# A change to a kernel

A Trainium2 kernel in raw Bass for eight cores. Each change is traced through the code before it is run; then its result is given, and at the end why.

## The inputs

From the reference program:

~~~python
kernel_name = 'mk_conv_preact_d2_conv_nhwc256_80073b'
_drawn_inputs = setup_inputs
def setup_inputs(seed: int = 0):
    np.random.seed(seed)
    _w = jnp.asarray
    def _rec_inputs():
        import jax
        import jax.numpy as jnp
        _gk = jax.random.key(seed)
        x = -0.000125 + 0.9999 * jax.random.normal(jax.random.fold_in(_gk, 1), (8, 128, 128, 256), jnp.float32)
        return x
    x = _rec_inputs()
    def _L0_conv_setup():
        import jax, jax.numpy as jnp
        import numpy as np
        B, H, W, C = (8, 128, 128, 256)
        key = jax.random.key(seed)
        k1, k2 = jax.random.split(key)
        x = jax.random.normal(k1, (B, H, W, C), dtype=jnp.float32)
        gamma = jax.random.normal(k2, (), dtype=jnp.float32)
        return {'x': x, 'gamma': gamma}
    _L0_conv_all = _L0_conv_setup()
    _L0_conv_in = {k: v for k, v in _L0_conv_all.items() if k in ('gamma', )}
    del _L0_conv_all
    def _L1_conv_setup():
        import jax, jax.numpy as jnp
        import numpy as np
        B, H, W, C = (32, 64, 64, 256)
        CROP = 48
        ITER_N = 5
        def _conv2d_same(y, w, b):
            out = jax.lax.conv_general_dilated(y, w, window_strides=(1, 1), padding='SAME', dimension_numbers=('NHWC', 'HWIO', 'NHWC'))
            return out + b
        key = jax.random.key(seed)
        k0, k1, k2 = jax.random.split(key, 3)
        x = jax.random.normal(k0, (B, H, W, C), dtype=jnp.float32)
        w1 = jax.random.normal(k1, (3, 3, C, C), dtype=jnp.float32) * 0.02
        b1 = jnp.zeros((C,), dtype=jnp.float32)
        w2 = jax.random.normal(k2, (3, 3, C, C), dtype=jnp.float32) * 0.02
        b2 = jnp.zeros((C,), dtype=jnp.float32)
        return {'x': x, 'w1': w1, 'b1': b1, 'w2': w2, 'b2': b2}
    _L1_conv_all = _L1_conv_setup()
    _L1_conv_in = {k: v for k, v in _L1_conv_all.items() if k in ('w1', 'b1', 'w2', 'b2', )}
    del _L1_conv_all
    return {
        "x": x,
        "L0_conv_gamma": _L0_conv_in["gamma"],
        "L1_conv_w1": _L1_conv_in["w1"],
        "L1_conv_b1": _L1_conv_in["b1"],
        "L1_conv_w2": _L1_conv_in["w2"],
        "L1_conv_b2": _L1_conv_in["b2"],
    }
def setup_inputs(seed=0):
    import zlib
    import numpy as np
    out = dict(_drawn_inputs(seed))
    spreads = {'L1_conv_b1': (0.0, 0.8), 'L1_conv_b2': (0.0, 0.3)}
    factors = {'L1_conv_w1': 200.0, 'L1_conv_w2': 8.0}
    for name, (base, spread) in spreads.items():
        noise = np.random.default_rng([zlib.crc32(name.encode()), seed]).standard_normal(out[name].shape)
        drawn = base * np.exp(spread * noise) if base else spread * noise
        out[name] = jnp.asarray(drawn.astype(out[name].dtype))
    for name, factor in factors.items():
        out[name] = (out[name] * factor).astype(out[name].dtype)
    return out
~~~

## The kernel

This version passes the check below. Parts that the changes do not touch are left out, as marked.

~~~python
import concourse.bass as bass
from concourse import mybir
from contextlib import ExitStack
f32 = mybir.dt.float32
f16 = mybir.dt.float16
ALU = mybir.AluOpType
ACT = mybir.ActivationFunctionType
AX = mybir.AxisListType
CORES = 8
H, W_, C = 128, 128, 256
N = H * W_
P = 128
KB = C // P
GN = C // 32
NG = C // GN
EPS = 1e-5
CROP = 48
CR0 = (H - CROP) // 2
M = CROP * CROP
NJ = M // C
MAXNEG = -3.0e38
NT = W_
CT = 8
AG = 4
GROUPS = NT // AG
HL = 4
H_AHEAD, L_AHEAD = 3, 2
CROP_CHUNKS = list(range(CR0 // CT, (CR0 + CROP) // CT))
OTHER_CHUNKS = [c for c in range(NT // CT) if c not in CROP_CHUNKS]
CHUNK_ORDER = [0, 5, 1, 6, 2, 7, 3, 8, 4, 9, 11, 10, 12, 13, 14, 15]
GROUP_ORDER = [c * (CT // AG) + i for c in CHUNK_ORDER for i in range(CT // AG)]
LOADS = [(g * AG, AG) for g in GROUP_ORDER[:4]] + [(c * CT, CT) for c in CHUNK_ORDER[2:]]
LOAD_OF = [0, 1, 2, 3] + [2 + g // 2 for g in range(4, GROUPS)]
CROP_GROUPS = [g for g in range(GROUPS) if GROUP_ORDER[g] * AG // CT in CROP_CHUNKS]
RING_PAIRS = [GROUP_ORDER[g] * (AG // 2) + i for g in range(GROUPS - HL, GROUPS) for i in range(AG // 2)]
OTHER_PAIRS = [c * (CT // 2) + i for c in OTHER_CHUNKS for i in range(CT // 2) if c * (CT // 2) + i not in RING_PAIRS]
CROP_PAIRS = [c * (CT // 2) + i for c in CROP_CHUNKS for i in range(CT // 2)]
DVE_SUMS = tuple(g for g in range(GROUPS) if (g * 9) // 16 != (g * 9 + 9) // 16 and g < 28)
PE_SUMS = tuple(g for g in range(GROUPS) if g not in DVE_SUMS)
FOLD_AFTER = 28
QUADRANT = 32
UNIT_ROWS = 9
UNITS = [(r, min(UNIT_ROWS, CROP - r)) for r in range(0, CROP, UNIT_ROWS)]
CROPMM = [(u, m) for u in range(len(UNITS)) for m in range(KB)]
CB = 3
TP_BANKS = ("TP0", "TP1")
GRAM_BANKS, CROP_BANKS, COV_BANKS = TP_BANKS + ("G0", "G1"), TP_BANKS + ("MAT",), TP_BANKS + ("ROW",)
MAX_BANKS = GRAM_BANKS + ("COL",)
ROOT_BANKS = TP_BANKS + ("ROW", "MAT")
CHAIN = [("asm", "RRRRRR", GRAM_BANKS), ("rank", "RRTT", MAX_BANKS), ("max", "TT", MAX_BANKS), ("sw", "E", TP_BANKS),
         ("crop", "EEE", CROP_BANKS), ("cov", "EE", TP_BANKS), ("casm", "EE", COV_BANKS), ("norm", "TTT", ROOT_BANKS)]
CHAIN += [(f"n{i}", "TTT", ROOT_BANKS) for i in range(6)] + [(f"v{i}", "TTE" if i < 3 else "TE", ROOT_BANKS) for i in range(4)]
CHAIN += [("w1", "EE", ROOT_BANKS), ("w2", "EE", ROOT_BANKS), ("gate", "EE", ROOT_BANKS), ("last", "EE", ROOT_BANKS)]
def steps_of(chain):
    n, plan, kinds = 0, {}, {"R": 0, "T": 0, "E": 0}
    for stage, kinds_here, _ in chain:
        plan[stage] = []
        for kind in kinds_here:
            plan[stage].append((n, kind, kinds[kind]))
            n, kinds[kind] = n + 1, kinds[kind] + 1
    assert kinds["R"] == len(RING_PAIRS) and kinds["T"] == len(OTHER_PAIRS), kinds
    return plan, kinds["E"]
STEPS, EARLY = steps_of(CHAIN)
ALL_STEPS = [step for stage, *_ in CHAIN for step in STEPS[stage]]
def banks_of(chain):
    used, bank_of, before = {}, [], []
    for stage, _, banks in chain:
        for n, _, _ in STEPS[stage]:
            bank = min(banks, key=lambda b: used.get(b, -1))
            bank_of.append(bank)
            before.append(used.get(bank))
            used[bank] = n
    return bank_of, before
BANK_OF, BANK_BEFORE = banks_of(CHAIN)
LAST_R, LAST_T = (max(i for stage in ("asm", "rank", "max") for _, k, i in STEPS[stage] if k == kind) for kind in "RT")
EARLY_PAIRS = (RING_PAIRS + OTHER_PAIRS)[:EARLY]
LATE_PAIRS = CROP_PAIRS + (RING_PAIRS + OTHER_PAIRS)[EARLY:]
WARM_UP = 24
OBANKS = 6
DVE_EARLY = 4
POOL_EARLY = EARLY - DVE_EARLY
LATE_STORES = [2] * ((len(LATE_PAIRS) - 2) // 2) + [1, 1]
def filling(**steps):
    def fill(stage):
        for n, kind, i in STEPS[stage]:
            if kind in steps:
                steps[kind](n, i)
    return fill
def build(nc, x, gamma, w1, b1, w2, b2, out):
    x_rows = x.rearrange("b h w c -> (b h) w c")
    out_rows = out.rearrange("b h w c -> (b h) w c")
    tap1, tap2 = [w[1, 1, :, :].rearrange("(k p) n -> p k n", p=P) for w in (w1, w2)]
    ctx = ExitStack()
    with ctx:
        def sb(name, shape, dt=f32):
            return ctx.enter_context(nc.sbuf_tensor(name, shape, dt))
        def sem(name):
            return ctx.enter_context(nc.semaphore(name))
        xs = sb("xs", [P, NT, C])
        parts = sb("parts", [P, KB * NJ * 2 * C], f16)
        hl = parts[:, 0:HL * AG * 2 * C].rearrange("p (s t c) -> p s t c", s=HL, t=AG)
        ghl = parts[:, :].rearrange("p (k j a c) -> p k j a c", k=KB, j=NJ, a=2)
        accp, accd = sb("accp", [P, AG * C]), sb("accd", [P, AG * C])
        e0, e1 = sb("e0", [P, 2 * C]), sb("e1", [P, 3 * P])
        dgm = sb("dgm", [P, KB, 2, P])
        ident, onesf = sb("ident", [P, P]), sb("onesf", [P, P])
        ident16 = sb("ident16", [P, P], f16)
        ident2 = sb("ident2", [P, 2, P])
        ones16, share = sb("ones16", [P, QUADRANT], f16), sb("share", [P, P])
        i15 = sb("i15", [P, KB, C])
        mask = sb("mask", [P, KB, NG])
        nhalf, half = sb("nhalf", [P, KB]), sb("half", [P, 1])
        vecol = sb("vecol", [P, KB])
        w1c, w2c = sb("w1c", [P, KB, C]), sb("w2c", [P, KB, C])
        b1c, b2c = sb("b1c", [P, KB]), sb("b2c", [P, KB])
        gam = sb("gam", [P, 1])
        gst, gst1 = sb("gst", [P, 2, NG]), sb("gst1", [P, 2, NG])
        sqm, ve = sb("sqm", [P, NG]), sb("ve", [P, NG])
        dgr = sb("dgr", [P, KB, P])
        nm_row, s_row, ns_row = sb("nm_row", [P, C]), sb("s_row", [P, C]), sb("ns_row", [P, C])
        bz_row, beta, unused = sb("bz_row", [P, C]), sb("beta", [P, C]), sb("unused", [P, C])
        alpha = sb("alpha", [P, C])
        c0 = sb("c0", [P, NG])
        picks = sb("picks", [P, 2, KB, NG])
        mcol, nmcol, shcol, r0col = (sb(n, [P, KB]) for n in ("mcol", "nmcol", "shcol", "r0col"))
# ... lines 126 to 131 left out
        scores_v, V_v, Q_v = (sb(n, [P, KB, C + 1]) for n in ("scores", "V", "Q"))
        scores, V, Q = (m[:, :, 0:C] for m in (scores_v, V_v, Q_v))
        Sc, dgW = (sb(n, [P, KB, C]) for n in ("Sc", "dgW"))
        g32 = sb("g32", [P, CB, UNIT_ROWS * CROP])
        gsum = sb("gsum", [P, KB, C])
        td, trs, tr, itr, trm, sq, ss = (sb(n, [P, 2]) for n in (
            "td", "trs", "tr", "itr", "trm", "sq", "ss"))
        A_v = accp[:, 0:KB * (C + 1)].rearrange("p (k c) -> p k c", k=KB)
# ... lines 140 to 144 left out
        def bank(name):
            return ctx.enter_context(nc.psum_tensor(name, [P, 2 * C], f32))
        G0, G1, ROW, MAT, COL, X0 = (bank(n) for n in ("G0", "G1", "ROW", "MAT", "COL", "X0"))
        TP = [bank(f"TP{i}") for i in range(2)]
# ... lines 149 to 153 left out
        C_H, C_Z, C_TR, C_V = 0, 2, 4, 8
        x_in = [sem(f"x_in{i}") for i in range(len(LOADS))]
        weights_in, small_in = sem("weights_in"), sem("small_in")
        pool_const, dve_const = sem("pool_const"), sem("dve_const")
        h_done, l_done, gram_read = sem("h_done"), sem("l_done"), sem("gram_read")
        accd_done = sem("accd_done")
        t_done, hT_done, lT_done = sem("t_done"), sem("hT_done"), sem("lT_done")
        r_done, r_copied = sem("r_done"), sem("r_copied")
# ... lines 162 to 165 left out
        column_moved = sem("column_moved")
        o_done, late_done = sem("o_done"), sem("late_done")
        stored_late, stored_early = sem("stored_late"), sem("stored_early")
        t16_done, t16_copied = sem("t16_done"), sem("t16_copied")
        early_ps, early_done = sem("early_ps"), sem("early_done")
        scaled_pool, shifted_pool = sem("scaled_pool"), sem("shifted_pool")
        scaled_dve, shifted_dve = sem("scaled_dve"), sem("shifted_dve")
# ... lines 173 to 177 left out
        def groups(row):
            return row.rearrange("p (g d) -> p g d", d=GN)
        def spread(cols):
            return cols.rearrange("p (g a) -> p g a", a=1).broadcast_to([P, NG, GN])
        def diag_blocks(k):
            blocks = (e0, e1)[k][:, :].rearrange("p (b c) -> p b c", c=P)
            return blocks[:, 1:3, :] if k else blocks[:, 0:3:2, :]
        def both_rows(row):
            return row[:, :].rearrange("p (a c) -> p a c", a=1).broadcast_to([P, 2, C])
        def split_x(q):
            both = xs[:, 2 * q:2 * q + 2, :].bitcast(f16)
            return both[:, :, 0:C], both[:, :, C:2 * C]
        def ns_bank(i, product, m, columns):
            return ns_ring[(2 * (2 * i + product) + m) % 3][:, 0:columns]
        def part(k, a):
            return xs[:, :, :].bitcast(f16)[:, :, (2 * a + k) * P:(2 * a + k + 1) * P]
        def parts_read(g):
            before = sum(c <= g for c in CROP_GROUPS)
            return (t16_done, before * (AG // 2)) if g in CROP_GROUPS else (gram_read, g + 1 - before)
        def group_x(g):
            t0 = GROUP_ORDER[g] * AG
            return xs[:, t0:t0 + AG, :]
        @block.sync
        def _(sp):
            for i, (t0, n) in enumerate(LOADS):
                sp.dma_start(xs[:, t0:t0 + n, :], x_rows[:, t0:t0 + n, :]).then_inc(x_in[i], 16)
                if i == 7:
                    sp.dma_start(w1c[:, :, :], tap1).then_inc(weights_in, 16)
                    sp.dma_start(w2c[:, :, :], tap2).then_inc(weights_in, 16)
                    sp.dma_start(b1c[:, :], b1.rearrange("(k p) -> p k", p=P),
                                 allow_slow_non_contiguous=True).then_inc(small_in, 16)
                    sp.dma_start(b2c[:, :], b2.rearrange("(k p) -> p k", p=P),
                                 allow_slow_non_contiguous=True).then_inc(small_in, 16)
                    sp.dma_start(gam[:, :], gamma.rearrange("(a n) -> a n", a=1).broadcast_to([P, 1])).then_inc(small_in, 16)
            done = 0
            for n in LATE_STORES:
                done += n
                sp.wait_ge(late_done, done)
                t0 = 2 * LATE_PAIRS[done - n]
                sp.dma_start(out_rows[:, t0:t0 + 2 * n, :], xs[:, t0:t0 + 2 * n, :]).then_inc(stored_late, 16)
            sp.wait_ge(stored_late, 16 * len(LATE_STORES))
            sp.wait_ge(stored_early, 16 * (EARLY // 2))
        @block.gpsimd
        def _(pool):
            g = nc.gpsimd
            g.memset(ident[:, :], 0.0)
            g.memset(ones16[:, :], 1.0)
            g.memset(share[:, :], 1.0 / QUADRANT)
            g.memset(onesf[:, :], 1.0)
            g.memset(mask[:, :, :], 1.0)
            g.memset(nhalf[:, :], -0.5)
            g.memset(half[:, :], 0.5).then_inc(pool_const, 1)
            pool.wait_ge(pool_const, 1)
            g.affine_select(out=ident[:, :], in_=ident[:, :], compare_op=ALU.not_equal, fill=1.0, base=0,
                            pattern=[[-1, P]], channel_multiplier=1).then_inc(pool_const, 1)
            g.affine_select(out=mask[:, :, :], in_=mask[:, :, :], compare_op=ALU.is_ge, fill=0.0, base=0,
                            pattern=[[P, KB], [-GN, NG]], channel_multiplier=1).then_inc(pool_const, 1)
            pool.wait_ge(pool_const, 3)
            g.affine_select(out=mask[:, :, :], in_=mask[:, :, :], compare_op=ALU.is_ge, fill=0.0, base=GN - 1,
                            pattern=[[-P, KB], [GN, NG]], channel_multiplier=-1).then_inc(pool_const, 1)
            pool.wait_ge(e["ve"], 1)
            g.tensor_tensor(r0col[:, :], vecol[:, :], nhalf[:, :], ALU.pow).then_inc(e["r0"], 1)
            pool.wait_ge(e["wsph"], 1)
            g.tensor_tensor(wsp[:, :, 1, :], Wm[:, :, :], wsp[:, :, 0, :], ALU.subtract).then_inc(e["wsp"], 1)
            pool.wait_ge(e["ve1"], 1)
            g.tensor_tensor(r1col[:, :], vecol[:, :], nhalf[:, :], ALU.pow).then_inc(e["r1"], 1)
            pool.wait_ge(e["trm"], 1)
            g.tensor_tensor(sq[:, 0:1], trm[:, 0:1], half[:, :], ALU.pow).then_inc(e["sq"], 1)
            for i, P_next in enumerate((scores_v, V_v)):
                pool.wait_ge(mat_act, 3 * i + 1)
                pool.wait_ge(mat_dve, 3 * i + 1)
                g.tensor_copy(P_next[:, :, C:C + 1], Q_v[:, :, C:C + 1]).then_inc(column_moved, 1)
            pool.wait_ge(e["beta"], 1)
            for i, q in enumerate(EARLY_PAIRS[:POOL_EARLY]):
                pool.wait_ge(early_done, i + 1)
                dst = xs[:, 2 * q:2 * q + 2, :]
                g.tensor_tensor(dst, dst, both_rows(alpha), ALU.mult).then_inc(scaled_pool, 1)
                pool.wait_ge(scaled_pool, i + 1)
                g.tensor_tensor(dst, dst, both_rows(beta), ALU.add).then_inc(shifted_pool, 1)
        @block.scalar
        def _(act):
            copy = lambda o, i: nc.scalar.activation(o, i, ACT.Copy)
            def t_step(n, i):
                q = OTHER_PAIRS[i]
                act.wait_ge(t_done, i + 1)
                copy(split_x(q)[0], step_banks[BANK_OF[n]][:, :].rearrange("p (t c) -> p t c", t=2)).then_inc(hT_done, 1)
            def e_step(n, i):
                q = EARLY_PAIRS[i]
                act.wait_ge(early_ps, i + 1)
                copy(xs[:, 2 * q:2 * q + 2, :], step_banks[BANK_OF[n]][:, :].rearrange("p (t c) -> p t c", t=2)).then_inc(early_done, 1)
            def r_step(n, i):
                t0 = 2 * RING_PAIRS[i]
                act.wait_ge(r_done, i + 1)
                copy(xs[:, t0:t0 + 2, :].bitcast(f16),
                     step_banks[BANK_OF[n]][:, :].bitcast(f16).rearrange("p (t c) -> p t c", t=2)).then_inc(r_copied, 1)
            fill = filling(R=r_step, T=t_step, E=e_step)
            def crop_t(gr):
                if gr not in CROP_GROUPS:
                    return
                act.wait_ge(l_done, gr + 1)
                if gr in DVE_SUMS:
                    act.wait_ge(accd_done, DVE_SUMS.index(gr) + 2)
                for j in range(AG // 2):
                    i = CROP_GROUPS.index(gr) * (AG // 2) + j
                    t0 = GROUP_ORDER[gr] * AG + 2 * j
                    act.wait_ge(t16_done, i + 1)
                    copy(xs[:, t0:t0 + 2, :].bitcast(f16),
                         TP[i % 2][:, :].bitcast(f16).rearrange("p (t c) -> p t c", t=2)).then_inc(t16_copied, 1)
            for gr in range(GROUPS):
                act.wait_ge(x_in[LOAD_OF[gr]], 16)
                if gr >= HL:
                    act.wait_ge(*parts_read(gr - HL))
                copy(hl[:, gr % HL, :, 0:C], group_x(gr)).then_inc(h_done, 1)
                crop_t(gr - H_AHEAD)
            for gr in range(GROUPS - H_AHEAD, GROUPS):
                crop_t(gr)
            act.wait_ge(e["psum_done"], 1)
            copy(accp[:, 0:2 * C], ROW[:, :]).then_inc(e["psum_read"], 1)
            act.wait_ge(e["gram"], 1)
            copy(e0[:, :], G0[:, :]).then_inc(e["e0"], 1)
            act.wait_ge(l_done, GROUPS)
            act.wait_ge(e["fold_d"], 1)
            fill("asm")
# ... lines 301 to 333 left out
            for i, P_next in enumerate((P1m, P2m, P3m)):
# ... lines 335 to 339 left out
                for m in range(KB):
                    act.wait_ge(mat_ps, 4 * i + 3 + m)
                    copy(P_next[:, m, :], ns_bank(i, 1, m, C)).then_inc(mat_act, 1)
                fill(f"n{2 * i + 1}")
            for st in ("v0", "v1", "v2", "v3", "w1"):
# ... lines 345 to 349 left out
            act.wait_ge(e["wfh"], 1)
            copy(wf[:, :, 0, :], V[:, :, :]).then_inc(e["wf"], 1)
            fill("last")
            for i in range(POOL_EARLY, EARLY, 2):
                act.wait_ge(shifted_dve, i - POOL_EARLY + 2)
                t0 = 2 * EARLY_PAIRS[i]
                act.dma_start(out_rows[:, t0:t0 + 4, :], xs[:, t0:t0 + 4, :]).then_inc(stored_early, 16)
            for i in range(0, POOL_EARLY, 2):
                act.wait_ge(shifted_pool, i + 2)
                t0 = 2 * EARLY_PAIRS[i]
                act.dma_start(out_rows[:, t0:t0 + 4, :], xs[:, t0:t0 + 4, :]).then_inc(stored_early, 16)
        @block.vector
        def _(dve):
            v = nc.vector
            tt, ts, stt, cp = v.tensor_tensor, v.tensor_scalar, v.scalar_tensor_tensor, v.tensor_copy
            links, turn = [0], [0]
            def link(ins):
                links[0] += 1
                ins.then_inc(link_sem, 1)
                dve.wait_ge(link_sem, links[0])
            def t_step(n, i):
                h, l = split_x(OTHER_PAIRS[i])
                dve.wait_ge(hT_done, i + 1)
                tt(l, step_banks[BANK_OF[n]][:, :].rearrange("p (t c) -> p t c", t=2), h, ALU.subtract).then_inc(lT_done, 1)
            fill = filling(T=t_step)
            def column(dst, per_group):
                pick = picks[:, turn[0]]
                turn[0] = 1 - turn[0]
                link(tt(pick, mask[:, :, :],
                        per_group.rearrange("p (a g) -> p a g", a=1).broadcast_to([P, KB, NG]), ALU.mult))
                return v.reduce_sum(dst, pick, AX.X)
            def row_to_column(col, row):
                return [v.tensor_tensor_reduce(out=unused[:, k * P:(k + 1) * P], in0=row[:, k * P:(k + 1) * P], in1=ident[:, :],
                                               scale=1.0, scalar=0.0, op0=ALU.mult, op1=ALU.add, accum_out=col[:, k:k + 1])
                        for k in range(KB)]
# ... lines 385 to 395 left out
            def whole():
                for k, piece in enumerate((e0, e1)):
                    last = tt(Sc[:, k, :], piece[:, 0:C], halves[k][:, 0:C], ALU.add)
                return last
# ... lines 400 to 409 left out
            for gr in range(GROUPS):
                x_g = group_x(gr)
                dve.wait_ge(h_done, gr + 1)
                if gr >= HL:
                    dve.wait_ge(*parts_read(gr - HL))
                tt(hl[:, gr % HL, :, C:2 * C], x_g, hl[:, gr % HL, :, 0:C], ALU.subtract).then_inc(l_done, 1)
                if gr in DVE_SUMS:
                    dve.wait_ge(x_in[LOAD_OF[gr]], 16)
                    dve.wait_ge(accd_done, DVE_SUMS.index(gr) + 1)
                    acc = accd[:, :].rearrange("p (t c) -> p t c", t=AG)
                    tt(acc, acc, x_g, ALU.add).then_inc(accd_done, 1)
                if gr == FOLD_AFTER:
                    dve.wait_ge(accd_done, len(DVE_SUMS) + 1)
                    link(tt(accd[:, 0:2 * C], accd[:, 0:2 * C], accd[:, 2 * C:4 * C], ALU.add))
                    tt(accd[:, 0:C], accd[:, 0:C], accd[:, C:2 * C], ALU.add).then_inc(e["fold_d"], 1)
            pieces("gram", ("e0", "e1", "u0", "u1"))
            for k in range(KB):
# ... lines 427 to 545 left out
            def vector_in(make):
                mv[0] += 1
                dve.wait_ge(mv_ps, mv[0])
                make(COL[:, C_V + KB * mv[0]:C_V + KB * (mv[0] + 1)]).then_inc(mv_in, 1)
            def plain(dst):
                return lambda ps: cp(vec[:, dst, :], ps)
            def by_t(dst, src):
                def make(ps):
                    link(ts(hid[:, 0, :], src, 1.5, None, ALU.mult))
                    return stt(out=vec[:, dst, :], in0=ps, scalar=-0.5, in1=hid[:, 0, :], op0=ALU.mult, op1=ALU.add)
                return make
# ... lines 557 to 604 left out
            link(tt(beta[:, :], alpha[:, :], bz_row[:, :], ALU.mult))
            tt(groups(beta[:, :]), groups(beta[:, :]), spread(c0[:, :]), ALU.add).then_inc(e["beta"], 1)
            fill("w2")
            fill("gate")
            dve.wait_ge(e["wf"], 1)
            dve.wait_ge(e["wfh"], 1)
            tt(wf[:, :, 1, :], V[:, :, :], wf[:, :, 0, :], ALU.subtract).then_inc(e["q"], 1)
            dve.wait_ge(e["beta"], 1)
            dve.wait_ge(early_done, EARLY)
            for i, q in enumerate(LATE_PAIRS):
                if i < DVE_EARLY:
                    dst = xs[:, 2 * EARLY_PAIRS[POOL_EARLY + i]:2 * EARLY_PAIRS[POOL_EARLY + i] + 2, :]
                    tt(dst, dst, both_rows(alpha), ALU.mult).then_inc(scaled_dve, 1)
                dve.wait_ge(o_done, i + 1)
                tt(xs[:, 2 * q:2 * q + 2, :], obanks[i % OBANKS][:, :].rearrange("p (t c) -> p t c", t=2),
                   both_rows(beta), ALU.add).then_inc(late_done, 1)
                if i < DVE_EARLY:
                    dve.wait_ge(scaled_dve, i + 1)
                    tt(dst, dst, both_rows(beta), ALU.add).then_inc(shifted_dve, 1)
        @block.tensor
        def _(pe):
            mm = nc.tensor.matmul
            def free_bank(n):
                before = BANK_BEFORE[n]
                if before is not None:
                    _, kind, i = ALL_STEPS[before]
                    pe.wait_ge(dict(R=r_copied, T=lT_done, E=early_done)[kind], i + 1)
                elif BANK_OF[n] in ("TP0", "TP1"):
                    pe.wait_ge(t16_copied, len(CROP_PAIRS))
            def t_step(n, i):
                q = OTHER_PAIRS[i]
                free_bank(n)
                for t in range(2):
                    for k in range(KB):
                        last = nc.tensor.transpose(step_banks[BANK_OF[n]][:, (KB * t + k) * P:(KB * t + k + 1) * P],
                                                   xs[:, 2 * q + t, k * P:(k + 1) * P], ident[:, :])
                last.then_inc(t_done, 1)
            def r_step(n, i):
                gr, j = GROUPS - HL + i // (AG // 2), i % (AG // 2)
                free_bank(n)
# ... lines 645 to 648 left out
                last.then_inc(r_done, 1)
            def product(ps, q, w):
                terms = [(a, k, b) for k in range(KB) for a, b in ((0, 0), (0, 1), (1, 0))]
                for t in range(2):
                    for j, (a, k, b) in enumerate(terms):
                        last = mm(ps[:, t * C:(t + 1) * C], part(k, a)[:, 2 * q + t, :], w[:, k, b, :],
                                  start=(j == 0), stop=(j + 1 == len(terms)))
                return last
            def e_step(n, i):
                free_bank(n)
                if i < len(RING_PAIRS):
                    pe.wait_ge(r_copied, i + 1)
                else:
                    pe.wait_ge(lT_done, i - len(RING_PAIRS) + 1)
                product(step_banks[BANK_OF[n]], EARLY_PAIRS[i], wsp).then_inc(early_ps, 1)
            fill = filling(R=r_step, T=t_step, E=e_step)
            def mat(ps, lhs, rhs, ready=lambda k: None):
                for k in range(KB):
                    ready(k)
                    last = [mm(ps[m], lhs[:, k, m * P:(m + 1) * P], rhs[:, k, :], start=(k == 0), stop=(k == KB - 1))
                            for m in range(KB)]
                return last
# ... lines 671 to 676 left out
            def row_of(ps, lhs, rhs):
                for k in range(KB):
                    last = mm(ps, lhs(k), rhs(k), start=(k == 0), stop=(k == KB - 1))
                return last
# ... lines 681 to 700 left out
            for gr in range(GROUPS):
                pe.wait_ge(l_done, gr + 1)
                if gr in PE_SUMS:
                    for t in range(AG):
                        last = mm(ROW[QUADRANT * t:QUADRANT * (t + 1), :], ones16[:, :], hl[:, gr % HL, t, :],
                                  start=(gr == PE_SUMS[0]), stop=(gr == PE_SUMS[-1]))
                    if gr == PE_SUMS[-1]:
                        last.then_inc(e["psum_done"], 1)
                for t in range(AG):
                    h = hl[:, gr % HL, t, :]
                    io = dict(start=(gr == 0 and t == 0), stop=(gr == GROUPS - 1 and t == AG - 1))
                    mm(G0[:, :], h[:, 0:P], h, **io)
                    last = mm(G1[:, 0:3 * P], h[:, P:C], h[:, P:2 * C], **io)
                if gr in CROP_GROUPS:
                    for j in range(AG // 2):
                        i = CROP_GROUPS.index(gr) * (AG // 2) + j
                        if i >= 2:
                            pe.wait_ge(t16_copied, i - 1)
                        ps = TP[i % 2][:, :].bitcast(f16)
                        for b in range(8):
                            last = nc.tensor.transpose(ps[:, b * P:(b + 1) * P],
                                                       hl[:, gr % HL, 2 * j + b // 4, (b % 4) * P:(b % 4 + 1) * P], ident16[:, :])
                        last.then_inc(t16_done, 1)
                else:
                    last.then_inc(gram_read if gr + 1 < GROUPS else e["gram"], 1)
            pe.wait_ge(e["fold_d"], 1)
            pe.wait_ge(e["psum_read"], 1)
            mm(ROW[:, 0:C], onesf[:, :], accd[:, 0:C], start=True, stop=False)
            mm(ROW[:, 0:C], share[:, :], accp[:, 0:C], start=False, stop=False)
            mm(ROW[:, 0:C], share[:, :], accp[:, C:2 * C], start=False, stop=True).then_inc(e["sums"], 1)
            transposed_pieces(("e0", "e1", "u0")).then_inc(e["S"], 1)
            pe.wait_ge(e["dgm"], 2)
# ... lines 733 to 745 left out
            def crop_product(i):
                u, m = CROPMM[i]
                row, rows = UNITS[u]
                ps = crop_banks[i % CB][:, 0:rows * CROP].rearrange("p (w h) -> p w h", h=rows)
                if i >= CB:
                    pe.wait_ge(g32_done, i - CB + 1)
                terms = [(k, w, a) for k in range(KB) for w, a in ((0, 0), (1, 0), (0, 1))]
                for j, (k, w, a) in enumerate(terms):
                    src = part(k, a)[:, CR0:CR0 + CROP, CR0 + row:CR0 + row + rows]
                    last = mm(ps, wsp[:, k, w, m * P:(m + 1) * P], src, start=(j == 0), stop=(j + 1 == len(terms)))
                last.then_inc(crop_ps, 1)
            pe.wait_ge(e["wsp"], 1)
            pe.wait_ge(t16_copied, len(CROP_PAIRS))
            fill("sw")
            pe.wait_ge(e["Q"], 1)
            row_of(MAT[:, 0:C], lambda k: onesf[:, :], lambda k: Q[:, k, :]).then_inc(e["qrow"], 1)
            crop_product(0)
            pe.wait_ge(r_copied, LAST_R + 1)
            pe.wait_ge(lT_done, LAST_T + 1)
            pe.wait_ge(e["shw_read"], 1)
            row_of(ROW[:, 0:C], lambda k: stat[:, 0, k, :], lambda k: Wm[:, k, :]).then_inc(e["mw"], 1)
            for i in range(1, len(CROPMM)):
                crop_product(i)
            fill("crop")
            pe.wait_ge(gs_done, len(CROPMM))
            row_of(ROW[:, 0:C], lambda k: onesf[:, :], lambda k: gsum[:, k, :]).then_inc(e["srow_ps"], 1)
            pe.wait_ge(gl_done, len(CROPMM))
            for i in range(NJ * KB):
                j, k = divmod(i, KB)
# ... lines 775 to 792 left out
            def column(i):
                return lambda k: vec[:, i, k:k + 1]
# ... lines 795 to 802 left out
                def b_ready(k):
                    pe.wait_ge((mat_act, mat_dve)[k], 3 * i + 1)
# ... lines 805 to 822 left out
            pe.wait_ge(weights_in, 2 * 16)
            matvec(C_H, w1c, column(0)).then_inc(e["h1ps"], 1)
            fill("w1")
            pe.wait_ge(small_in, 3 * 16)
            pe.wait_ge(e["hb"], 1)
            matvec(C_Z, w2c, lambda k: hid[:, 1, k:k + 1]).then_inc(e["z"], 1)
            fill("w2")
            row_from_diagonal("dga", COL[:, C:2 * C], "alpha")
            fill("gate")
            fill("last")
            pe.wait_ge(e["q"], 1)
            pe.wait_ge(lT_done, len(OTHER_PAIRS))
            for i, q in enumerate(LATE_PAIRS):
                if i == obanks.index(ROW):
                    pe.wait_ge(early_done, EARLY)
                if i >= OBANKS:
                    pe.wait_ge(late_done, i - OBANKS + 1)
                product(obanks[i % OBANKS], q, wf).then_inc(o_done, 1)
_INS = ["x", "L0_conv_gamma", "L1_conv_w1", "L1_conv_b1", "L1_conv_w2", "L1_conv_b2"]
def kernel(**inputs):
    import numpy as _np
    import concourse.bacc as _bacc
    from concourse import mybir as _mybir
    from concourse.bass_utils import run_bass_kernel_spmd as _run
    nc = _bacc.Bacc("TRN2", target_bir_lowering=False, num_devices=CORES)
    arrays, args = {}, []
    for name in _INS:
        a = _np.ascontiguousarray(inputs[name])
# ... lines 851 to 854 left out
        args.append(nc.dram_tensor(f"in_{name}", shape, _mybir.dt.from_np(a.dtype), kind="ExternalInput").ap())
    args.append(nc.dram_tensor("out_0", (1, H, W_, C), f32, kind="ExternalOutput").ap())
# ... lines 857 to 861 left out
~~~

## The check

Each version is built for the chip and then run in the instruction-level simulator with its race detector on. The run must end, and the outputs must be finite and agree with the reference within bounds. A version can fail by a data race, a semaphore race, a deadlock, NaN or inf, wrong values, a read of memory that it has not written, or a refusal by the build. The simulator fills memory that was never written with NaN and refuses most reads of bytes that still belong to an earlier tile. The race detector takes semaphore waits and drains, with what follows from them, as order. Queue order serves between TensorE's matmuls and transposes, except in the row-tile case below; on another engine it does not order a compute instruction's write after an earlier compute instruction's read, whatever the distance. It also counts as data races, when nothing orders them, two engines on one PSUM bank and 32-partition quadrant, reads included; two matmuls from different row tiles of one tiling mode into one bank and quadrant; and two Pool instructions in which different Q7 cores both read or both write the same 16 partitions, the cores being counted from each operand's start partition. A wait on an engine's compute instruction covers its earlier compute instructions. Most reads of SBUF or PSUM bytes last written under another tensor's name are refused, padding included.

## Change 1, to the kernel above

~~~diff
--- before.py
+++ after.py
@@ -24,18 +24,21 @@
 AG = 4
 GROUPS = NT // AG
 HL = 4
-H_AHEAD, L_AHEAD = 3, 2
+KEEP = 8
 CROP_CHUNKS = list(range(CR0 // CT, (CR0 + CROP) // CT))
 OTHER_CHUNKS = [c for c in range(NT // CT) if c not in CROP_CHUNKS]
-CHUNK_ORDER = [0, 5, 1, 6, 2, 7, 3, 8, 4, 9, 11, 10, 12, 13, 14, 15]
+CHUNK_ORDER = OTHER_CHUNKS + CROP_CHUNKS
 GROUP_ORDER = [c * (CT // AG) + i for c in CHUNK_ORDER for i in range(CT // AG)]
-LOADS = [(g * AG, AG) for g in GROUP_ORDER[:4]] + [(c * CT, CT) for c in CHUNK_ORDER[2:]]
-LOAD_OF = [0, 1, 2, 3] + [2 + g // 2 for g in range(4, GROUPS)]
-CROP_GROUPS = [g for g in range(GROUPS) if GROUP_ORDER[g] * AG // CT in CROP_CHUNKS]
+ALONE = (0, 1, 2, 3, GROUPS - 2, GROUPS - 1)
+LOADS = [(GROUP_ORDER[g] * AG, AG if g in ALONE else CT) for g in range(GROUPS) if g in ALONE or g % 2 == 0]
+LOAD_OF = [sum(i in ALONE or i % 2 == 0 for i in range(g + 1)) - 1 for g in range(GROUPS)]
+KEPT = range(GROUPS - HL - KEEP, GROUPS - HL)
 RING_PAIRS = [GROUP_ORDER[g] * (AG // 2) + i for g in range(GROUPS - HL, GROUPS) for i in range(AG // 2)]
-OTHER_PAIRS = [c * (CT // 2) + i for c in OTHER_CHUNKS for i in range(CT // 2) if c * (CT // 2) + i not in RING_PAIRS]
+OTHER_PAIRS = [c * (CT // 2) + i for c in OTHER_CHUNKS for i in range(CT // 2)]
 CROP_PAIRS = [c * (CT // 2) + i for c in CROP_CHUNKS for i in range(CT // 2)]
-DVE_SUMS = tuple(g for g in range(GROUPS) if (g * 9) // 16 != (g * 9 + 9) // 16 and g < 28)
+T_PAIRS, STAGED_PAIRS = OTHER_PAIRS[:4], OTHER_PAIRS[4:]
+STAGES = 4
+DVE_SUMS = tuple(range(1, 25, 2))
 PE_SUMS = tuple(g for g in range(GROUPS) if g not in DVE_SUMS)
 FOLD_AFTER = 28
 QUADRANT = 32
@@ -48,24 +51,28 @@
 MAX_BANKS = GRAM_BANKS + ("COL",)
 ROOT_BANKS = TP_BANKS + ("ROW", "MAT")
 CHAIN = [("asm", "RRRRRR", GRAM_BANKS), ("rank", "RRTT", MAX_BANKS), ("max", "TT", MAX_BANKS), ("sw", "E", TP_BANKS),
-         ("crop", "EEE", CROP_BANKS), ("cov", "EE", TP_BANKS), ("casm", "EE", COV_BANKS), ("norm", "TTT", ROOT_BANKS)]
-CHAIN += [(f"n{i}", "TTT", ROOT_BANKS) for i in range(6)] + [(f"v{i}", "TTE" if i < 3 else "TE", ROOT_BANKS) for i in range(4)]
-CHAIN += [("w1", "EE", ROOT_BANKS), ("w2", "EE", ROOT_BANKS), ("gate", "EE", ROOT_BANKS), ("last", "EE", ROOT_BANKS)]
+         ("crop", "SSEEE", CROP_BANKS), ("cov", "SSSSEE", TP_BANKS), ("casm", "SSSSEE", COV_BANKS), ("norm", "SS", ROOT_BANKS)]
+CHAIN += [(f"n{i}", "SSE", ROOT_BANKS) for i in range(6)] + [(f"v{i}", "SSE", ROOT_BANKS) for i in range(4)]
+CHAIN += [("w1", "SSEE", ROOT_BANKS), ("w2", "SSEE", ROOT_BANKS), ("gate", "EE", ROOT_BANKS), ("last", "EE", ROOT_BANKS)]
 def steps_of(chain):
-    n, plan, kinds = 0, {}, {"R": 0, "T": 0, "E": 0}
+    n, plan, kinds = 0, {}, {"R": 0, "T": 0, "E": 0, "S": 0}
     for stage, kinds_here, _ in chain:
         plan[stage] = []
         for kind in kinds_here:
             plan[stage].append((n, kind, kinds[kind]))
             n, kinds[kind] = n + 1, kinds[kind] + 1
-    assert kinds["R"] == len(RING_PAIRS) and kinds["T"] == len(OTHER_PAIRS), kinds
+    assert [kinds[k] for k in "RTS"] == [len(RING_PAIRS), len(T_PAIRS), len(STAGED_PAIRS)], kinds
     return plan, kinds["E"]
 STEPS, EARLY = steps_of(CHAIN)
 ALL_STEPS = [step for stage, *_ in CHAIN for step in STEPS[stage]]
 def banks_of(chain):
     used, bank_of, before = {}, [], []
     for stage, _, banks in chain:
-        for n, _, _ in STEPS[stage]:
+        for n, kind, _ in STEPS[stage]:
+            if kind == "S":
+                bank_of.append(None)
+                before.append(None)
+                continue
             bank = min(banks, key=lambda b: used.get(b, -1))
             bank_of.append(bank)
             before.append(used.get(bank))
@@ -73,11 +80,11 @@
     return bank_of, before
 BANK_OF, BANK_BEFORE = banks_of(CHAIN)
 LAST_R, LAST_T = (max(i for stage in ("asm", "rank", "max") for _, k, i in STEPS[stage] if k == kind) for kind in "RT")
-EARLY_PAIRS = (RING_PAIRS + OTHER_PAIRS)[:EARLY]
-LATE_PAIRS = CROP_PAIRS + (RING_PAIRS + OTHER_PAIRS)[EARLY:]
+EARLY_PAIRS = (T_PAIRS + CROP_PAIRS)[:EARLY]
+LATE_PAIRS = (T_PAIRS + CROP_PAIRS)[EARLY:] + STAGED_PAIRS
 WARM_UP = 24
 OBANKS = 6
-DVE_EARLY = 4
+DVE_EARLY = 8
 POOL_EARLY = EARLY - DVE_EARLY
 LATE_STORES = [2] * ((len(LATE_PAIRS) - 2) // 2) + [1, 1]
 def filling(**steps):
@@ -99,6 +106,15 @@
         xs = sb("xs", [P, NT, C])
         parts = sb("parts", [P, KB * NJ * 2 * C], f16)
         hl = parts[:, 0:HL * AG * 2 * C].rearrange("p (s t c) -> p s t c", s=HL, t=AG)
+        kept = sb("kept", [P, KEEP * AG * 2 * C], f16)
+        keep = kept[:, :].rearrange("p (s t c) -> p s t c", s=KEEP, t=AG)
+        stage = kept[:, 0:STAGES * AG * 2 * C].rearrange("p (s q t c) -> p s q t c", s=STAGES, q=AG // 2, t=2)
+        taken = [STAGES * AG * C]
+        def over(n):
+            words = kept[:, :].bitcast(f32)[:, taken[0]:taken[0] + n]
+            taken[0] += n
+            assert taken[0] <= KEEP * AG * C
+            return words
         ghl = parts[:, :].rearrange("p (k j a c) -> p k j a c", k=KB, j=NJ, a=2)
         accp, accd = sb("accp", [P, AG * C]), sb("accd", [P, AG * C])
         e0, e1 = sb("e0", [P, 2 * C]), sb("e1", [P, 3 * P])
@@ -111,15 +127,15 @@
         mask = sb("mask", [P, KB, NG])
         nhalf, half = sb("nhalf", [P, KB]), sb("half", [P, 1])
         vecol = sb("vecol", [P, KB])
-        w1c, w2c = sb("w1c", [P, KB, C]), sb("w2c", [P, KB, C])
+        w1c, w2c = (over(KB * C).rearrange("p (k c) -> p k c", k=KB) for _ in range(2))
         b1c, b2c = sb("b1c", [P, KB]), sb("b2c", [P, KB])
         gam = sb("gam", [P, 1])
         gst, gst1 = sb("gst", [P, 2, NG]), sb("gst1", [P, 2, NG])
         sqm, ve = sb("sqm", [P, NG]), sb("ve", [P, NG])
         dgr = sb("dgr", [P, KB, P])
-        nm_row, s_row, ns_row = sb("nm_row", [P, C]), sb("s_row", [P, C]), sb("ns_row", [P, C])
-        bz_row, beta, unused = sb("bz_row", [P, C]), sb("beta", [P, C]), sb("unused", [P, C])
-        alpha = sb("alpha", [P, C])
+        nm_row, s_row, ns_row = sb("nm_row", [P, C]), over(C), over(C)
+        bz_row, beta, unused = sb("bz_row", [P, C]), over(C), sb("unused", [P, C])
+        alpha = over(C)
         c0 = sb("c0", [P, NG])
         picks = sb("picks", [P, 2, KB, NG])
         mcol, nmcol, shcol, r0col = (sb(n, [P, KB]) for n in ("mcol", "nmcol", "shcol", "r0col"))
@@ -132,8 +148,8 @@
         scores_v, V_v, Q_v = (sb(n, [P, KB, C + 1]) for n in ("scores", "V", "Q"))
         scores, V, Q = (m[:, :, 0:C] for m in (scores_v, V_v, Q_v))
         Sc, dgW = (sb(n, [P, KB, C]) for n in ("Sc", "dgW"))
-        g32 = sb("g32", [P, CB, UNIT_ROWS * CROP])
-        gsum = sb("gsum", [P, KB, C])
+        g32 = over(CB * UNIT_ROWS * CROP).rearrange("p (b n) -> p b n", b=CB)
+        gsum = over(KB * C).rearrange("p (k c) -> p k c", k=KB)
         td, trs, tr, itr, trm, sq, ss = (sb(n, [P, 2]) for n in (
             "td", "trs", "tr", "itr", "trm", "sq", "ss"))
         A_v = accp[:, 0:KB * (C + 1)].rearrange("p (k c) -> p k c", k=KB)
@@ -166,7 +182,9 @@
         column_moved = sem("column_moved")
         o_done, late_done = sem("o_done"), sem("late_done")
         stored_late, stored_early = sem("stored_late"), sem("stored_early")
-        t16_done, t16_copied = sem("t16_done"), sem("t16_copied")
+        turned_kept = sem("turned_kept")
+        turned = [sem(f"turned{i}") for i in range(STAGES)]
+        sh_done, sl_done = sem("sh_done"), sem("sl_done")
         early_ps, early_done = sem("early_ps"), sem("early_done")
         scaled_pool, shifted_pool = sem("scaled_pool"), sem("shifted_pool")
         scaled_dve, shifted_dve = sem("scaled_dve"), sem("shifted_dve")
@@ -191,9 +209,12 @@
             return ns_ring[(2 * (2 * i + product) + m) % 3][:, 0:columns]
         def part(k, a):
             return xs[:, :, :].bitcast(f16)[:, :, (2 * a + k) * P:(2 * a + k + 1) * P]
-        def parts_read(g):
-            before = sum(c <= g for c in CROP_GROUPS)
-            return (t16_done, before * (AG // 2)) if g in CROP_GROUPS else (gram_read, g + 1 - before)
+        def half_of(g):
+            return keep[:, g - KEPT[0]] if g in KEPT else hl[:, g % HL]
+        def ring_before(g):
+            return g - HL - KEEP if g >= KEPT[-1] else g - HL
+        def staged(i):
+            return stage[:, (i // 2) % STAGES, i % 2]
         def group_x(g):
             t0 = GROUP_ORDER[g] * AG
             return xs[:, t0:t0 + AG, :]
@@ -202,13 +223,27 @@
             for i, (t0, n) in enumerate(LOADS):
                 sp.dma_start(xs[:, t0:t0 + n, :], x_rows[:, t0:t0 + n, :]).then_inc(x_in[i], 16)
                 if i == 7:
-                    sp.dma_start(w1c[:, :, :], tap1).then_inc(weights_in, 16)
-                    sp.dma_start(w2c[:, :, :], tap2).then_inc(weights_in, 16)
                     sp.dma_start(b1c[:, :], b1.rearrange("(k p) -> p k", p=P),
                                  allow_slow_non_contiguous=True).then_inc(small_in, 16)
                     sp.dma_start(b2c[:, :], b2.rearrange("(k p) -> p k", p=P),
                                  allow_slow_non_contiguous=True).then_inc(small_in, 16)
                     sp.dma_start(gam[:, :], gamma.rearrange("(a n) -> a n", a=1).broadcast_to([P, 1])).then_inc(small_in, 16)
+            for gr in KEPT:
+                t0 = GROUP_ORDER[gr] * AG
+                sp.wait_ge(l_done, gr + 1)
+                if gr in DVE_SUMS:
+                    sp.wait_ge(accd_done, DVE_SUMS.index(gr) + 2)
+                sp.dma_start_transpose(xs[:, t0:t0 + AG, :].bitcast(f16).rearrange("p t (b h) -> p (t b) h", h=P),
+                                       half_of(gr).rearrange("p t c -> p (t c)")).then_inc(turned_kept, 16)
+            sp.wait_ge(turned_kept, 16 * KEEP)
+            sp.wait_ge(gram_read, KEPT[-1] + 1)
+            sp.dma_start(w1c, tap1).then_inc(weights_in, 16)
+            sp.dma_start(w2c, tap2).then_inc(weights_in, 16)
+            for s in range(len(STAGED_PAIRS) // 2):
+                t0 = 2 * STAGED_PAIRS[2 * s]
+                sp.wait_ge(sl_done, 2 * s + 2)
+                sp.dma_start_transpose(xs[:, t0:t0 + AG, :].bitcast(f16).rearrange("p t (b h) -> p (t b) h", h=P),
+                                       stage[:, s % STAGES].rearrange("p q t c -> p (q t c)")).then_inc(turned[s % STAGES], 16)
             done = 0
             for n in LATE_STORES:
                 done += n
@@ -270,27 +305,17 @@
                 act.wait_ge(r_done, i + 1)
                 copy(xs[:, t0:t0 + 2, :].bitcast(f16),
                      step_banks[BANK_OF[n]][:, :].bitcast(f16).rearrange("p (t c) -> p t c", t=2)).then_inc(r_copied, 1)
-            fill = filling(R=r_step, T=t_step, E=e_step)
-            def crop_t(gr):
-                if gr not in CROP_GROUPS:
-                    return
-                act.wait_ge(l_done, gr + 1)
-                if gr in DVE_SUMS:
-                    act.wait_ge(accd_done, DVE_SUMS.index(gr) + 2)
-                for j in range(AG // 2):
-                    i = CROP_GROUPS.index(gr) * (AG // 2) + j
-                    t0 = GROUP_ORDER[gr] * AG + 2 * j
-                    act.wait_ge(t16_done, i + 1)
-                    copy(xs[:, t0:t0 + 2, :].bitcast(f16),
-                         TP[i % 2][:, :].bitcast(f16).rearrange("p (t c) -> p t c", t=2)).then_inc(t16_copied, 1)
+            def s_step(n, i):
+                t0 = 2 * STAGED_PAIRS[i]
+                if i // 2 >= STAGES:
+                    act.wait_ge(turned[(i // 2) % STAGES], 16 * (i // 2 // STAGES))
+                copy(staged(i)[:, :, 0:C], xs[:, t0:t0 + 2, :]).then_inc(sh_done, 1)
+            fill = filling(R=r_step, T=t_step, E=e_step, S=s_step)
             for gr in range(GROUPS):
                 act.wait_ge(x_in[LOAD_OF[gr]], 16)
-                if gr >= HL:
-                    act.wait_ge(*parts_read(gr - HL))
-                copy(hl[:, gr % HL, :, 0:C], group_x(gr)).then_inc(h_done, 1)
-                crop_t(gr - H_AHEAD)
-            for gr in range(GROUPS - H_AHEAD, GROUPS):
-                crop_t(gr)
+                if gr >= HL and gr not in KEPT:
+                    act.wait_ge(gram_read, ring_before(gr) + 1)
+                copy(half_of(gr)[:, :, 0:C], group_x(gr)).then_inc(h_done, 1)
             act.wait_ge(e["psum_done"], 1)
             copy(accp[:, 0:2 * C], ROW[:, :]).then_inc(e["psum_read"], 1)
             act.wait_ge(e["gram"], 1)
@@ -350,14 +375,14 @@
             act.wait_ge(e["wfh"], 1)
             copy(wf[:, :, 0, :], V[:, :, :]).then_inc(e["wf"], 1)
             fill("last")
-            for i in range(POOL_EARLY, EARLY, 2):
-                act.wait_ge(shifted_dve, i - POOL_EARLY + 2)
-                t0 = 2 * EARLY_PAIRS[i]
-                act.dma_start(out_rows[:, t0:t0 + 4, :], xs[:, t0:t0 + 4, :]).then_inc(stored_early, 16)
             for i in range(0, POOL_EARLY, 2):
                 act.wait_ge(shifted_pool, i + 2)
                 t0 = 2 * EARLY_PAIRS[i]
                 act.dma_start(out_rows[:, t0:t0 + 4, :], xs[:, t0:t0 + 4, :]).then_inc(stored_early, 16)
+                if i % 4 == 2 and i // 2 < DVE_EARLY:
+                    act.wait_ge(shifted_dve, i // 2 + 1)
+                    t0 = 2 * EARLY_PAIRS[POOL_EARLY + i // 2 - 1]
+                    act.dma_start(out_rows[:, t0:t0 + 4, :], xs[:, t0:t0 + 4, :]).then_inc(stored_early, 16)
         @block.vector
         def _(dve):
             v = nc.vector
@@ -368,10 +393,14 @@
                 ins.then_inc(link_sem, 1)
                 dve.wait_ge(link_sem, links[0])
             def t_step(n, i):
-                h, l = split_x(OTHER_PAIRS[i])
+                h, l = split_x(T_PAIRS[i])
                 dve.wait_ge(hT_done, i + 1)
                 tt(l, step_banks[BANK_OF[n]][:, :].rearrange("p (t c) -> p t c", t=2), h, ALU.subtract).then_inc(lT_done, 1)
-            fill = filling(T=t_step)
+            def s_step(n, i):
+                t0 = 2 * STAGED_PAIRS[i]
+                dve.wait_ge(sh_done, i + 1)
+                tt(staged(i)[:, :, C:2 * C], xs[:, t0:t0 + 2, :], staged(i)[:, :, 0:C], ALU.subtract).then_inc(sl_done, 1)
+            fill = filling(T=t_step, S=s_step)
             def column(dst, per_group):
                 pick = picks[:, turn[0]]
                 turn[0] = 1 - turn[0]
@@ -410,9 +439,9 @@
             for gr in range(GROUPS):
                 x_g = group_x(gr)
                 dve.wait_ge(h_done, gr + 1)
-                if gr >= HL:
-                    dve.wait_ge(*parts_read(gr - HL))
-                tt(hl[:, gr % HL, :, C:2 * C], x_g, hl[:, gr % HL, :, 0:C], ALU.subtract).then_inc(l_done, 1)
+                if gr >= HL and gr not in KEPT:
+                    dve.wait_ge(gram_read, ring_before(gr) + 1)
+                tt(half_of(gr)[:, :, C:2 * C], x_g, half_of(gr)[:, :, 0:C], ALU.subtract).then_inc(l_done, 1)
                 if gr in DVE_SUMS:
                     dve.wait_ge(x_in[LOAD_OF[gr]], 16)
                     dve.wait_ge(accd_done, DVE_SUMS.index(gr) + 1)
@@ -612,15 +641,16 @@
             dve.wait_ge(e["beta"], 1)
             dve.wait_ge(early_done, EARLY)
             for i, q in enumerate(LATE_PAIRS):
-                if i < DVE_EARLY:
-                    dst = xs[:, 2 * EARLY_PAIRS[POOL_EARLY + i]:2 * EARLY_PAIRS[POOL_EARLY + i] + 2, :]
+                j = i // 4
+                dst = xs[:, 2 * EARLY_PAIRS[min(POOL_EARLY + j, EARLY - 1)]:2 * EARLY_PAIRS[min(POOL_EARLY + j, EARLY - 1)] + 2, :]
+                if i % 4 == 1 and j < DVE_EARLY:
                     tt(dst, dst, both_rows(alpha), ALU.mult).then_inc(scaled_dve, 1)
+                if i % 4 == 3 and j < DVE_EARLY:
+                    dve.wait_ge(scaled_dve, j + 1)
+                    tt(dst, dst, both_rows(beta), ALU.add).then_inc(shifted_dve, 1)
                 dve.wait_ge(o_done, i + 1)
                 tt(xs[:, 2 * q:2 * q + 2, :], obanks[i % OBANKS][:, :].rearrange("p (t c) -> p t c", t=2),
                    both_rows(beta), ALU.add).then_inc(late_done, 1)
-                if i < DVE_EARLY:
-                    dve.wait_ge(scaled_dve, i + 1)
-                    tt(dst, dst, both_rows(beta), ALU.add).then_inc(shifted_dve, 1)
         @block.tensor
         def _(pe):
             mm = nc.tensor.matmul
@@ -629,10 +659,8 @@
                 if before is not None:
                     _, kind, i = ALL_STEPS[before]
                     pe.wait_ge(dict(R=r_copied, T=lT_done, E=early_done)[kind], i + 1)
-                elif BANK_OF[n] in ("TP0", "TP1"):
-                    pe.wait_ge(t16_copied, len(CROP_PAIRS))
             def t_step(n, i):
-                q = OTHER_PAIRS[i]
+                q = T_PAIRS[i]
                 free_bank(n)
                 for t in range(2):
                     for k in range(KB):
@@ -656,10 +684,8 @@
                 return last
             def e_step(n, i):
                 free_bank(n)
-                if i < len(RING_PAIRS):
-                    pe.wait_ge(r_copied, i + 1)
-                else:
-                    pe.wait_ge(lT_done, i - len(RING_PAIRS) + 1)
+                if i < len(T_PAIRS):
+                    pe.wait_ge(lT_done, i + 1)
                 product(step_banks[BANK_OF[n]], EARLY_PAIRS[i], wsp).then_inc(early_ps, 1)
             fill = filling(R=r_step, T=t_step, E=e_step)
             def mat(ps, lhs, rhs, ready=lambda k: None):
@@ -702,27 +728,16 @@
                 pe.wait_ge(l_done, gr + 1)
                 if gr in PE_SUMS:
                     for t in range(AG):
-                        last = mm(ROW[QUADRANT * t:QUADRANT * (t + 1), :], ones16[:, :], hl[:, gr % HL, t, :],
+                        last = mm(ROW[QUADRANT * t:QUADRANT * (t + 1), :], ones16[:, :], half_of(gr)[:, t, :],
                                   start=(gr == PE_SUMS[0]), stop=(gr == PE_SUMS[-1]))
                     if gr == PE_SUMS[-1]:
                         last.then_inc(e["psum_done"], 1)
                 for t in range(AG):
-                    h = hl[:, gr % HL, t, :]
+                    h = half_of(gr)[:, t, :]
                     io = dict(start=(gr == 0 and t == 0), stop=(gr == GROUPS - 1 and t == AG - 1))
                     mm(G0[:, :], h[:, 0:P], h, **io)
                     last = mm(G1[:, 0:3 * P], h[:, P:C], h[:, P:2 * C], **io)
-                if gr in CROP_GROUPS:
-                    for j in range(AG // 2):
-                        i = CROP_GROUPS.index(gr) * (AG // 2) + j
-                        if i >= 2:
-                            pe.wait_ge(t16_copied, i - 1)
-                        ps = TP[i % 2][:, :].bitcast(f16)
-                        for b in range(8):
-                            last = nc.tensor.transpose(ps[:, b * P:(b + 1) * P],
-                                                       hl[:, gr % HL, 2 * j + b // 4, (b % 4) * P:(b % 4 + 1) * P], ident16[:, :])
-                        last.then_inc(t16_done, 1)
-                else:
-                    last.then_inc(gram_read if gr + 1 < GROUPS else e["gram"], 1)
+                last.then_inc(gram_read if gr + 1 < GROUPS else e["gram"], 1)
             pe.wait_ge(e["fold_d"], 1)
             pe.wait_ge(e["psum_read"], 1)
             mm(ROW[:, 0:C], onesf[:, :], accd[:, 0:C], start=True, stop=False)
@@ -755,10 +770,11 @@
                     last = mm(ps, wsp[:, k, w, m * P:(m + 1) * P], src, start=(j == 0), stop=(j + 1 == len(terms)))
                 last.then_inc(crop_ps, 1)
             pe.wait_ge(e["wsp"], 1)
-            pe.wait_ge(t16_copied, len(CROP_PAIRS))
             fill("sw")
             pe.wait_ge(e["Q"], 1)
             row_of(MAT[:, 0:C], lambda k: onesf[:, :], lambda k: Q[:, k, :]).then_inc(e["qrow"], 1)
+            pe.wait_ge(turned_kept, 16 * KEEP)
+            pe.wait_ge(r_copied, len(RING_PAIRS))
             crop_product(0)
             pe.wait_ge(r_copied, LAST_R + 1)
             pe.wait_ge(lT_done, LAST_T + 1)
@@ -831,8 +847,10 @@
             fill("gate")
             fill("last")
             pe.wait_ge(e["q"], 1)
-            pe.wait_ge(lT_done, len(OTHER_PAIRS))
             for i, q in enumerate(LATE_PAIRS):
+                if q in STAGED_PAIRS:
+                    s = STAGED_PAIRS.index(q) // 2
+                    pe.wait_ge(turned[s % STAGES], 16 * (s // STAGES + 1))
                 if i == obanks.index(ROW):
                     pe.wait_ge(early_done, EARLY)
                 if i >= OBANKS:
@@ -844,7 +862,7 @@
     import concourse.bacc as _bacc
     from concourse import mybir as _mybir
     from concourse.bass_utils import run_bass_kernel_spmd as _run
-    nc = _bacc.Bacc("TRN2", target_bir_lowering=False, num_devices=CORES)
+    nc = _bacc.Bacc("TRN2", target_bir_lowering=False, num_devices=CORES, dynamic_dma_scratch_size=1024)
     arrays, args = {}, []
     for name in _INS:
         a = _np.ascontiguousarray(inputs[name])
~~~

### Trace

1. Hunks in order.
 - Constants: `KEEP`, `CHUNK_ORDER`, `LOADS`/`LOAD_OF`, `KEPT`, `T_PAIRS`/`STAGED_PAIRS`, `DVE_SUMS`.
 - `CHAIN`: new kind S, with no bank. `EARLY_PAIRS`, `LATE_PAIRS` and `DVE_EARLY` change.
 - SBUF: new `kept` with views `keep`, `stage`, and `over` for w1c, w2c, s_row, ns_row, beta, alpha, g32, gsum.
 - Semaphores: t16 pair out; `turned_kept`, `turned[4]`, `sh_done`, `sl_done` in.
 - SP: DMA transposes of kept groups and stage slots; weight loads move later.
 - ACT/DVE: `crop_t` removed, `s_step` added, ring waits rewritten, early stores and early DVE work interleaved.
 - PE: crop transposes and t16 waits removed; `turned_kept`, `r_copied`, `turned` waits added.
 - `dynamic_dma_scratch_size=1024`.

2. Index tables. CROP_CHUNKS = 5..10, so the chunk order is 0-4, 11-15, 5-10, and groups 20..31 are the crop. KEPT = 20..27 (chunks 5-8, t 40..71). Ring groups 28..31 cover t 72..87, pairs 36..43. OTHER_PAIRS has 40 entries, T_PAIRS 0..3, STAGED_PAIRS 36.
 R: 6+2 = 8. T: 4. S: 2+4+4+2+12+8+2+2 = 36. The assert holds. E: 1+3+2+2+6+4+2+2+2+2 = 26.
 EARLY_PAIRS = 0..3, 20..41. LATE_PAIRS = 42, 43 plus 36 staged = 38; LATE_STORES sums to 18*2+2 = 38, and each two-pair store takes neighbours.

3. Loads. Groups 0-3 alone, even groups 4..28 as chunks (13), 30 and 31 alone: 19 loads. LOAD_OF[4] = LOAD_OF[5] = 4, LOAD_OF[30] = 17, LOAD_OF[31] = 18. All tiles are covered once.

4. Ring reuse. Groups 4..19 wait `gram_read` >= g-3. Group 28 uses hl slot 0, last used by 16; `ring_before(28)` = 16, wait 17. Group 31 gives 19, wait 20. Every group below 31 now increments `gram_read` once, because the crop branch has gone. Kept slots have no earlier user. Agrees.

5. Space in `over`. kept is 16384 f16 = 8192 words; the start is 4*4*256 = 4096. The views take 512+512+4*256+3*9*48 (1296)+512 = 3856, ending at 7952, inside the assert. SBUF growth: 32768 bytes added, 4096+4096+5184+2048 = 15424 removed, net 17344; the scratch setting is smaller. Some allocations are in left-out lines, so the whole total cannot be formed. No printed Pool instruction is a DMA, so the descriptor ring has no visible user. All views belong to tensor `kept`, so the foreign-name refusal does not apply.

6. Does a kept transpose overwrite x too early? SP waits `l_done` gr+1, and DVE had waited `h_done`, so the ACT copy and the DVE subtract have read. For 21 and 23, `accd_done` index+2 is asked: group 23 is index 11, wait 13, reached after one initial and twelve sums. Even groups and 25, 27 are summed by PE from `half_of`, not xs. Closed.

7. Is the transpose legal and correctly laid out? Source [128, 2048] f16 in SBUF, destination SBUF [128, 16, 128] f16, issued from SP. The Trainium skill's DMA page asks HWDGE, 2-byte dtype, partitions a multiple of 16, 32-byte alignment, SBUF destination: slots are 4096 bytes, so all hold. The same page's corruption warning concerns two transposing streams; every transpose here is on SP. Block b lands at columns b*128 of each t, with b = 0, 1 high and 2, 3 low, which is what `part(k, a)` indexes as (2a+k)*P.

8. Kept memory reused by weights. w1c and w2c occupy words 4096..5119, kept slot 4. SP first waits `turned_kept` 128 (all eight DMAs full, so no partial count can satisfy it) and `gram_read` 28, PE's read of group 27. Then the loads go out. PE waits `weights_in` only before w1. Closed.

9. Kept memory reused by g32, gsum and rows. g32 is filled from `crop_ps` results; PE waits `turned_kept` before `crop_product(0)`, so a writer after `crop_ps` follows both transposes and Gram reads. The writers of s_row and ns_row are left out; alpha and beta are used at the end of the printed DVE code. Nothing printed contradicts the order.

10. First use of stage slots. `s_step` asks nothing for s = 0..3, though those bytes were kept groups 20..23. Does ACT know the transposes ended? ACT waited `e["gram"]`, which covers PE, not DMA. Slot 0 is first written in stage "crop". ACT's lines there are left out; PE's `fill("crop")` follows all crop products, and a matching ACT place after `crop_ps` gives the order through PE's `turned_kept` wait. Possible gap, not shown by printed lines.

11. Stage slot recycling. Pair i uses slot (i//2)%4. At i = 8, s = 4: ACT waits `turned[0]` 16. At i = 35, s = 17: `turned[1]` 64, the fourth use. DVE waits `sh_done` 36 before its low half, SP waits `sl_done` 2s+2 = 36, then overwrites xs. The next increment of one `turned[k]` needs the ACT wait on the previous one, so no two DMAs share an interval. PE's late wait 16*(s//4+1) for s = 17 is 80, matching uses 1, 5, 9, 13, 17.

12. Does DVE call fill for the new S stages? "w2" is printed, as is "gate", which has no DVE step at all; calls for crop, cov, casm and w1 lie in left-out lines. A missing one would starve `sl_done`. The printed "w2" and "gate" calls, no-ops for the old T-only DVE fill, show calls made even for stages without DVE work. Unresolved, without evidence of a fault.

13. Banks. Removing the TP wait goes with removing crop transposes. S entries append None, keeping `BANK_OF` aligned with n. sw takes TP0, crop MAT, TP1, TP0, cov TP1, TP0, casm ROW, TP1, then n0 MAT. `BANK_BEFORE` names only R, T or E, so the `dict` lookup has its key. MAT, TP0 and ROW were already open to the older norm stage.

14. Early products. E 0..3 wait `lT_done` 1..4. E 4 onward are crop pairs, from stage cov on, after PE waited `turned_kept` 128 and `r_copied` 8. ACT overwrites pair 20 only after `early_ps` 5, behind every crop product in PE order; the Trainium skill states matmuls complete in program order. The removed late wait on `lT_done` is replaced by the `turned[s % STAGES]` waits before the staged pairs' products; LAST_T+1 = 4, before the mw product, was there already.

15. Tail. POOL_EARLY = 18 gives nine Pool stores; i = 2, 6, 10, 14 add four DVE stores, 13 = EARLY//2. DVE multiplies at late i = 1, 5, ..29 and adds at 3, ..31, with `scaled_dve` j+1 between; eight of each. ACT's last `shifted_dve` wait is 8. SP issues stage transposes before late stores, and neither needs a later SP action. No cycle.

16. Weighing. Printed counts, slot reuse, bank order and xs overwrites close. Two possible faults rest on unseen lines: a race on the first stage write (step 10), then a starved `sl_done` (step 12). The riskiest printed access, SP's transpose over live xs, is closed by `sp.wait_ge(l_done, gr + 1)` with the `accd_done` wait. A pass is forecast.

Verdict before the run: it passes the check (chance of passing: 71 in 100).

### Result

The version passed the check. It also gave the right result on a Trainium2 chip.

## Why change 1 passed

A near version failed with a data race:

~~~text
RaceCondition: Single-core race (core 0)
WRITE(kept) without proper synchronization with prior op READ(kept) which is PE instruction #269, but this WRITE is only synchronized with PE instructions through #184. The current op is SDMA packets on HWDGE queue of SP (qSPDynamicHW) engines 0,1,2,3,4,5,6,7,8,9,10,11,12,13,14,15 (#30 on engine 0).
Prior Instruction I-1504 :  PE Matmult out=[dt.float32@G0_set:[[512, 128], [1, 512]]] in=[dt.float16@kept_set+8192:[[16384, 128], [1, 512]], dt.float16@kept_set+8192:[[16384, 128], [1, 128]]] start_tensor_calc=False stop_tensor_calc=False tile_size=(128, 128) tile_position=(0, 0) 
[cut]
~~~

From that version to this one:

~~~diff
--- before.py
+++ after.py
@@ -237,4 +237,5 @@
                                        half_of(gr).rearrange("p t c -> p (t c)")).then_inc(turned_kept, 16)
             sp.wait_ge(turned_kept, 16 * KEEP)
+            sp.wait_ge(gram_read, KEPT[-1] + 1)
             sp.dma_start(w1c, tap1).then_inc(weights_in, 16)
             sp.dma_start(w2c, tap2).then_inc(weights_in, 16)
~~~

The easiest place to break was the reuse of `kept`. `over` starts at word `STAGES*AG*C` = 4096, which is f16 element 8192, so `w1c` and `w2c` lie on kept slot 4, the high and low halves of group 24. Three readers use that slot: DVE's subtract, which takes the high half and is covered by SP's `l_done` waits; the SP transposes, covered by `sp.wait_ge(turned_kept, 16 * KEEP)`; and PE's Gram and sum matmuls.

The transposes wait only on `l_done` (and `accd_done`), so their completion says nothing of PE's reads of those slots. Through DVE, SP inherits at most `gram_read` 16, which DVE asked for at group 19; for kept groups DVE does not wait on `gram_read`.

The near version lacked `sp.wait_ge(gram_read, KEPT[-1] + 1)`. Its message pairs PE's G0 matmul reading `kept_set+8192` with a WRITE(kept) from SP's queue. The message does not name the write; SP's only writes to `kept` are the two loads, and only `w1c` covers those elements. The count of 28 covers groups 0 to 27, hence all Gram and sum reads of `kept`.

The deciding rule is the check's: semaphore waits, with what follows from them, give order. The code applies it. The near version on a chip: not run.

The trace in hindsight. Step 8 decided it: it located the weights on slot 4 and closed the hazard with `gram_read` 28 beside the full `turned_kept` count of 128, which is the near version's missing line. Step 16 ranked the transpose over `xs` as riskiest instead, although the near failure was at step 8's place. Steps 9, 10 and 12 rested partly on left-out lines: the writers of `s_row` and `ns_row`, ACT's order before the first stage write, and DVE's `fill` calls. The simulator pass settles those for the checker: no race was reported and `sl_done` was not starved. Step 5 could not form the space total; the build accepted it.

To carry over. When a change lays new DMA destinations over a buffer, list every engine that still reads it: a completed transpose that waited only for the producers of its source does not order the matmuls reading the same bytes.
